# A change to a kernel

A Trainium2 kernel in raw Bass. Each change is traced through the code before it is run; then its result is given, and at the end why.

## The inputs

The reference program's inputs, by name, type and shape:

~~~text
L0_attn_resid: float32 [2, 1024, 128]
L0_attn_norm_w: float32 [128]
L0_attn_skip_w: float32 [256, 128]
L0_attn_in_w: float32 [256, 128]
L0_attn_conv_w: float32 [256, 1, 4]
L0_attn_conv_b: float32 [256]
L0_attn_Wd1: float32 [64, 256]
L0_attn_Wd2_w: float32 [256, 64]
L0_attn_Wd2_b: float32 [256]
L0_attn_WB: float32 [16, 256]
L0_attn_WC: float32 [16, 256]
L0_attn_A_log: float32 [256, 16]
L0_attn_W_D: float32 [256]
L0_attn_out_w: float32 [128, 256]
L0_ffn_Wqkv: float32 [6, 128, 3072]
L0_ffn_q_scale: float32 [6, 64]
L0_ffn_k_scale: float32 [6, 64]
L0_ffn_Wo: float32 [6, 1024, 128]
L0_ffn_ln_g: float32 [6, 128]
L0_ffn_ln_b: float32 [6, 128]
L0_ffn_W1: float32 [6, 128, 682]
L0_ffn_b1: float32 [6, 682]
L0_ffn_W2: float32 [6, 341, 128]
L0_ffn_b2: float32 [6, 128]
L0_c: float32 [2, 128]
L0_wmod: float32 [128, 768]
~~~

## The kernel

This version passes the check below. Parts that the changes do not touch are left out, as marked.

~~~python
from contextlib import ExitStack
import numpy as np
import concourse.bass as bass
from concourse import mybir
F32 = mybir.dt.float32
BF16 = mybir.dt.bfloat16
ALU = mybir.AluOpType
ACT = mybir.ActivationFunctionType
AX = mybir.AxisListType
P = 128
B, L, D = 2, 1024, 128
T = B * L
TILES = T // P
CH = 512
NCH = T // CH
E, N, DDELTA, DCONV = 256, 16, 64, 4
HALVES = E // P
EPS = 1e-5
DEPTH, HEADS, DH, WIN = 6, 16, 64, 32
INNER = HEADS * DH
PAIRS = HEADS // 2
STEP = 256
STEPS = T // STEP
PER_LAYER = PAIRS * STEPS
DI = int(D * 4 * 2 / 3)
MT = [(0, 128), (128, 128), (256, DI - 256)]
PAD = WIN
NEG = -1e30
LN_SCALE = 2.0 ** 16
NVEC = 9
def wait(eng, sem, value):
    if isinstance(value, int) and value <= 0:
        return
    eng.wait_ge(sem, value)
def load_exp_ln(nc, act):
    act.add_instruction(mybir.InstLoadActFuncSet(name=nc.get_next_instruction_name(), act_func_set_id=6))
def stand(eng, sem):
    eng.sem_inc(sem, 1)
def bcast_last(ap, n):
    return ap.unsqueeze(len(ap.shape)).to_broadcast(list(ap.shape) + [n])
def mamba_block(nc, d, keep):
    with ExitStack() as ctx:
        def sb(name, shape, dt=F32):
            return ctx.enter_context(nc.sbuf_tensor(name, shape, dt))
        def sem(name):
            return ctx.enter_context(nc.semaphore(name))
        XT, XRES, XS, MOD, ident, ones, epsc = (keep[k] for k in ("XT", "XRES", "XS", "MOD", "ident", "ones", "epsc"))
        ps = keep["ps"]
        x_in = sb("x_in", [P, TILES, D])
        H1 = sb("H1", [P, T])
        XN = sb("XN", [P, T])
        scr = sb("scr", [P, 10, L])
        XP = sb("XP", [P, HALVES, B, L + DCONV - 1])
        XC = sb("XC", [P, HALVES, T])
        DL = sb("DL", [P, HALVES, T])
        U = sb("U", [P, HALVES, T])
        SK = sb("SK", [P, HALVES, T])
        T1 = sb("T1", [DDELTA, T])
        mid_t = sb("mid_t", [2 * N, T], BF16)
        BCS = sb("BCS", [6 * N, T], BF16)
        SEL = sb("SEL", [6 * N, 2 * N, P], BF16)
# ... lines 62 to 74 left out
        def role(k, c):
            return flat[:, (k * NCH + c) * CH:(k * NCH + c + 1) * CH]
        BCF = U[0:2 * N, 0, :]
        R1 = U[0:2 * N, 1, :]
        AE = [scr[:, 0, :], scr[:, 1, :]]
        BB = [scr[:, 2, :], scr[:, 3, :]]
        DU = [scr[:, 4, :], scr[:, 5, :]]
        HS = [scr[:, 6, :], scr[:, 7, :]]
        HC = [scr[:, 8, :], scr[:, 9, :]]
# ... lines 84 to 98 left out
        y_d, y_g, o_ps, o_h, x_new = (sem(k) for k in ("y_d", "y_g", "o_ps", "o_h", "x_new"))
# ... lines 100 to 109 left out
        def chunk(t, c):
            return t[:, c * CH:(c + 1) * CH]
        def modcol(j, b):
            return MOD[:, j, b:b + 1]
        block = ctx.enter_context(nc.Block())
        @block.sync
        def _(sp):
            sp.dma_start(x_in[:], d["x"]).then_inc(ld_x, 16)
            for dst, src in loads:
                sp.dma_start(dst, src).then_inc(ld_w, 16)
            sp.wait_ge(ld_x, 16)
            sp.wait_ge(ld_w, all_w)
        @block.tensor
        def _(pe):
            def layer_norm(src_ready, mean_sem, cen_sem, sq_sem, var_sem, std_sem):
                for i in range(NCH + 1):
                    if i < NCH:
                        wait(pe, src_ready, i + 1)
                        wait(pe, cen_sem, i - 1)
                        nc.tensor.matmul(ps[:, 2 + i % 2, :], ones[:], chunk(XT, i),
                                         start=True, stop=True).then_inc(mean_sem, 1)
                    if i >= 1:
                        c = i - 1
                        wait(pe, sq_sem, c + 1)
                        wait(pe, std_sem, c - 1)
                        nc.tensor.matmul(ps[:, 4 + c % 2, :], ones[:], role(1, c),
                                         start=True, stop=True).then_inc(var_sem, 1)
            pe.wait_ge(s_id, 1)
            pe.wait_ge(ld_x, 16)
            for c in range(NCH):
                wait(pe, s_xt, c - 1)
                for k in range(CH // P):
                    mm = nc.tensor.transpose(ps[:, c % 2, k * P:(k + 1) * P], x_in[:, c * 4 + k, :], ident[:])
                mm.then_inc(s_xtp, 1)
            pe.wait_ge(ld_w, all_w)
            pe.wait_ge(s_silu_c, 1)
            for j in range(6):
                mm = nc.tensor.matmul(ps[:, 7, j * B:(j + 1) * B], w_mod[:, j * D:(j + 1) * D], cT[:],
                                      start=True, stop=True)
            mm.then_inc(s_mod, 1)
            pe.wait_ge(s_const, 1)
            layer_norm(s_xt, mean_ps, cen, sq, var_ps, std)
            pe.wait_ge(s_mod_sb, 1)
            for c in range(NCH):
                wait(pe, r_sq, c + 1)
                wait(pe, r_std, c - 1)
                nc.tensor.matmul(ps[:, 6 + c % 2, :], ones[:], role(1, c), start=True, stop=True).then_inc(r_ps, 1)
            for c in range(NCH):
                pe.wait_ge(xn, c + 1)
                for k in range(4):
# ... lines 160 to 164 left out
                    nc.tensor.matmul(ps[:, q % 8, :], w[:, (k % 2) * P:(k % 2 + 1) * P], chunk(XN, c),
                                     start=True, stop=True).then_inc(pj_ps, 1)
            pe.wait_ge(pj, 4 * NCH)
            pe.wait_ge(xc, HALVES * B)
            for c in range(NCH):
                for h in range(HALVES):
                    mm = nc.tensor.matmul(ps[0:DDELTA + 2 * N, c, :], w_cat[:, h, :], chunk(XC[:, h, :], c),
                                          start=(h == 0), stop=(h == HALVES - 1))
                mm.then_inc(cat_ps, 1)
            for n in range(NCH * HALVES):
                c, h = n // 2, n % 2
# ... lines 176 to 178 left out
                nc.tensor.matmul(ps[:, 4 + n % 4, :], w_d2[:, h * P:(h + 1) * P], chunk(T1, c),
                                 start=True, stop=True).then_inc(dl_ps, 1)
            def spread(row, bank, b):
                for k in range(2):
                    mm = nc.tensor.matmul(ps[:, bank + k, :], SEL[:, row, :],
                                          BCS[:, b * L + k * CH:b * L + (k + 1) * CH], start=True, stop=True)
                return mm
            def spread_b(b, n):
                wait(pe, b_sb, b * N + n)
                spread(n, 0, b).then_inc(b_ps, 1)
            def state(b, n, first=False, ahead=True, last=False):
                if ahead:
                    spread_b(b, n + 2)
                wait(pe, hc, (b * N + n) * HALVES)
                spread(n + N, 2, b).then_inc(c_ps, 1)
                for h in range(HALVES):
# ... lines 195 to 197 left out
                    for k in range(2):
                        mm = nc.tensor.matmul(ps[:, 4 + 2 * h + k, :], ident[:], HC[h][:, k * CH:(k + 1) * CH],
                                              start=first, stop=last, skip_group_check=True)
                    mm.then_inc(yacc, 1)
            pe.wait_ge(lo, 1)
            pe.wait_ge(s_sel, 4)
# ... lines 204 to 213 left out
            for c in range(NCH):
# ... lines 215 to 217 left out
                for h in range(HALVES):
                    mm = nc.tensor.matmul(ps[:, c, :], w_out[:, h, :], chunk(XC[:, h, :], c),
                                          start=(h == 0), stop=(h == HALVES - 1))
                mm.then_inc(o_ps, 1)
            pe.wait_ge(x_new, NCH)
            layer_norm(x_new, m2_ps, cen2, sq2, v2_ps, std2)
        @block.scalar
        def _(act):
            def layer_norm(cen_sem, sq_sem, var_sem, std_sem):
                for i in range(NCH + 1):
                    if i < NCH:
                        act.wait_ge(cen_sem, i + 1)
                        nc.scalar.activation(role(1, i), role(0, i), ACT.Square).then_inc(sq_sem, 1)
                    if i >= 1:
                        c = i - 1
                        act.wait_ge(var_sem, c + 1)
                        nc.scalar.activation(role(2, c), ps[:, 4 + c % 2, :], ACT.Sqrt,
                                             bias=epsc[:]).then_inc(std_sem, 1)
            act.wait_ge(ld_w, all_w)
            nc.scalar.activation(cT[:], cT[:], ACT.Silu).then_inc(s_silu_c, 1)
            for c in range(NCH):
                act.wait_ge(s_xtp, c + 1)
                nc.scalar.copy(chunk(XT, c), ps[:, c % 2, :]).then_inc(s_xt, 1)
            act.wait_ge(s_const, 1)
            layer_norm(cen, sq, var_ps, std)
# ... lines 243 to 254 left out
            for q in range(4 * NCH):
                c, k = q // 4, q % 4
                act.wait_ge(pj_ps, q + 1)
                if k < 2:
                    dst = XP[:, k, c // 2, DCONV - 1 + (c % 2) * CH:DCONV - 1 + (c % 2 + 1) * CH]
                    nc.scalar.copy(dst, ps[:, q % 8, :]).then_inc(pj, 1)
                else:
                    nc.scalar.activation(chunk(SK[:, k - 2, :], c), ps[:, q % 8, :], ACT.Silu).then_inc(pj, 1)
# ... lines 263 to 268 left out
            for c in range(NCH):
                act.wait_ge(cat_ps, c + 1)
                nc.scalar.copy(chunk(T1, c), ps[0:DDELTA, c, :]).then_inc(t1c, 1)
                nc.scalar.copy(chunk(BCF, c), ps[DDELTA:DDELTA + 2 * N, c, :]).then_inc(bcf, 1)
            NS = NCH * HALVES
            for n in range(NS):
# ... lines 275 to 283 left out
            def copy_b(b, n, par):
                act.wait_ge(b_ps, b * N + n + 1)
                wait(act, du, (b * N + n - 1) * HALVES)
                nc.scalar.copy(BB[par], ps[:, 0:2, :].rearrange("p a b -> p (a b)")).then_inc(b_sb, 1)
            def decay(b, n, h):
                t = (b * N + n) * HALVES + h
                wait(act, scan, t - 1)
                nc.scalar.activation(AE[h], DL[:, h, b * L:(b + 1) * L], ACT.Exp,
                                     scale=a_neg[:, h, bass.ds(n, 1)]).then_inc(ae, 1)
# ... lines 293 to 295 left out
            for b in range(B):
                def two(m, b=b, last=False):
                    for dn in range(2):
                        if not (last and dn == 1):
                            copy_b(b, 2 * m + dn + 1, 1 - dn)
                        for h in range(HALVES):
                            decay(b, 2 * m + dn, h)
# ... lines 303 to 313 left out
        def _(dve):
# ... lines 315 to 350 left out
            G = HALVES * B
# ... lines 352 to 391 left out
            def do_scan(b, n, h):
                t = (b * N + n) * HALVES + h
                dve.wait_ge(ae, t + 1)
                dve.wait_ge(du, t + 1)
                wait(dve, hc, t - 1)
                nc.vector.tensor_tensor_scan(HS[h], AE[h], DU[h], 0.0, ALU.mult, ALU.add).then_inc(scan, 1)
            def do_hc(b, n, h):
                t = (b * N + n) * HALVES + h
                dve.wait_ge(scan, t + 1)
                dve.wait_ge(c_ps, b * N + n + 1)
                wait(dve, yacc, t - 1)
                nc.vector.tensor_tensor(HC[h], HS[h], ps[:, 2:4, :].rearrange("p a b -> p (a b)"),
                                        ALU.mult).then_inc(hc, 1)
            for b in range(B):
                def one(n, b=b):
                    do_scan(b, n, 1)
                    do_hc(b, n, 0)
                    do_scan(b, n + 1, 0)
                    do_hc(b, n, 1)
# ... lines 411 to 423 left out
            for c in range(NCH):
                dve.wait_ge(o_ps, c + 1)
                nc.vector.tensor_tensor(chunk(H1, c), chunk(H1, c), ps[:, c, :], ALU.add).then_inc(o_h, 1)
                dve.wait_ge(o_h, c + 1)
# ... lines 428 to 437 left out
        @block.gpsimd
        def _(pool):
            nc.gpsimd.memset(ident[:], 0.0).then_inc(s_id0, 1)
            pool.wait_ge(s_id0, 1)
            nc.gpsimd.affine_select(out=ident[:], in_=ident[:], compare_op=ALU.not_equal, fill=1.0, base=0,
                                    pattern=[[-1, P]], channel_multiplier=1).then_inc(s_id, 1)
            nc.gpsimd.memset(ones[:], 1.0 / D)
            nc.gpsimd.memset(epsc[:], EPS).then_inc(s_const, 1)
            nc.gpsimd.memset(XP[:, :, :, 0:DCONV - 1], 0.0).then_inc(s_pads, 1)
            nc.gpsimd.memset(XS[:, :, 0:PAD + 1], 0.0).then_inc(s_pads, 1)
            nc.gpsimd.memset(SEL[:], 0.0).then_inc(s_sel, 1)
            for k in range(3):
                pool.wait_ge(s_sel, k + 1)
                nc.gpsimd.affine_select(out=SEL[:], in_=SEL[:], compare_op=ALU.not_equal, fill=1.0, base=-2 * N * k,
                                        pattern=[[-1, 2 * N], [0, P]], channel_multiplier=1).then_inc(s_sel, 1)
            def modulate(z_sem, out, j_scale, j_shift, out_sem):
                for c in range(NCH):
                    pool.wait_ge(z_sem, c + 1)
                    nc.gpsimd.tensor_scalar(chunk(out, c), role(3, c), modcol(j_scale, c // 2), modcol(j_shift, c // 2),
                                            ALU.mult, ALU.add).then_inc(out_sem, 1)
            pool.wait_ge(s_modf, 9)
            modulate(z, H1, 1, 0, hh)
            def drive(b, n, par, h):
                t = (b * N + n) * HALVES + h
                pool.wait_ge(b_sb, b * N + n + 1)
                wait(pool, scan, t - 1)
                nc.gpsimd.tensor_tensor(DU[h], U[:, h, b * L:(b + 1) * L], BB[par], ALU.mult).then_inc(du, 1)
            def gate(b, h):
                pool.wait_ge(y_d, b * HALVES + h + 1)
                v = XC[:, h, b * L:(b + 1) * L]
                nc.gpsimd.tensor_tensor(v, v, SK[:, h, b * L:(b + 1) * L], ALU.mult).then_inc(y_g, 1)
            for b in range(B):
                def two(m, b=b):
                    for dn in range(2):
                        for h in range(HALVES):
                            drive(b, 2 * m + dn, dn, h)
                if b > 0:
                    for h in range(HALVES):
                        gate(b - 1, h)
                pool.wait_ge(u_done, HALVES)
                two(0)
                with pool.Fori(1, N // 2) as m:
                    two(m)
            for h in range(HALVES):
                gate(B - 1, h)
            for c in range(NCH):
                pool.wait_ge(x_new, c + 1)
                nc.gpsimd.tensor_copy(chunk(XRES, c), chunk(XT, c)).then_inc(kept, 1)
            pool.wait_ge(kept, NCH)
            pool.wait_ge(cen2, NCH)
            modulate(z2, XT, 4, 3, h2)
def transformer_block(nc, d, keep):
    with ExitStack() as ctx:
        def sb(name, shape, dt=F32):
            return ctx.enter_context(nc.sbuf_tensor(name, shape, dt))
        def sem(name):
            return ctx.enter_context(nc.semaphore(name))
        XT, XRES, XS, MOD, ident, ones, epsc = (keep[k] for k in ("XT", "XRES", "XS", "MOD", "ident", "ones", "epsc"))
        ps = keep["ps"]
        W = sb("W", [P, PAIRS, 3, P])
        WO = sb("WO", [P, PAIRS, D])
        W1 = sb("W1", [P, 2 * DI])
        W2 = sb("W2", [P, 3, D])
        VEC = sb("VEC", [P, NVEC, DEPTH])
        CUR = sb("CUR", [P, NVEC])
        QKS = sb("QKS", [P, DEPTH, 2, DH])
        QK4 = sb("QK4", [P, 2, 2, DH])
        TC = sb("TC", [P, L // P, 2 * P])
        TS = sb("TS", [P, L // P, 2 * P])
        MASK = sb("MASK", [P, 2, 2, P])
        lnb = sb("lnb", [P, 1])
        QKT = sb("QKT", [P, 2, B, PAD + L])
        V = sb("V", [P, TILES, 4, DH + 1])
        OT = sb("OT", [P, NCH, PAIRS, CH])
        RAW = sb("RAW", [P, 2, 8, DH])
        SQ = sb("SQ", [P, 2, 8, DH])
        PC = sb("PC", [P, 2, 8, DH])
        PS = sb("PS", [P, 2, 8, DH])
        QK = sb("QK", [P, 2, 8, DH])
        SS = sb("SS", [P, 2, 8])
        RN = sb("RN", [P, 2, 8])
        SM = sb("SM", [P, 2, 4, DH])
        MX = sb("MX", [P, 2, 4])
        PR = sb("PR", [P, 2, 2, P])
        PT = sb("PT", [P, 2, 2, P])
        RC = sb("RC", [P, 2, 4])
        ON = sb("ON", [P, 2, 4, DH])
        OUT = sb("OUT", [P, TILES, D])
        ld_c = sem("ld_c")
        w_qkv, w_tab, w_o, w_1, w_2 = (sem(k) for k in ("w_qkv", "w_tab", "w_o", "w_1", "w_2"))
        (qkv_ps, raw, sq, v_cp, ss, prods, ssm, lns, rn, rot, qk, qkT_ps, qkT, s_ps, sm, mx, sub, pr, pT_ps, pT, o_ps,
         rc, on, oT_ps, oT) = (sem("a_" + k) for k in (
             "qkv_ps", "raw", "sq", "v_cp", "ss", "prods", "ssm", "lns", "rn", "rot", "qk", "qkT_ps", "qkT", "s_ps", "sm",
             "mx", "sub", "pr", "pT_ps", "pT", "o_ps", "rc", "on", "oT_ps", "oT"))
        (cur, q4, tabs, wo_ps, x1, xs_top, xs_bot, mean_ps, cen, fsq, var_ps, std, rstd, z, xg, w1_ps, gel, hid,
         w2_ps, x2, ns_top, ns_bot) = (sem("f_" + k) for k in (
             "cur", "q4", "tabs", "wo_ps", "x1", "xs_top", "xs_bot", "mean_ps", "cen", "sq", "var_ps", "std",
             "rstd", "z", "xg", "w1_ps", "gel", "hid", "w2_ps", "x2", "ns_top", "ns_bot"))
        fin, fT_ps, fcp, stored = (sem(k) for k in ("fin", "fT_ps", "fcp", "stored"))
        paced_pe = sem("paced_pe")
        s_ones, s_lnb, s_vz = sem("s_ones"), sem("s_lnb"), sem("s_vz")
        NCONST = 5 + 3
        qkv_dram = d["Wqkv"].rearrange("l p (t i m) -> l p i t m", t=3, i=PAIRS)
        wo_dram = d["Wo"].rearrange("l (i p) m -> l p i m", p=P)
        def tokens(c):
            return slice(c * CH, (c + 1) * CH)
        def xs_cols(c):
            return XS[:, c // 2, PAD + (c % 2) * CH:PAD + (c % 2 + 1) * CH]
        def scratch(c, k):
            return OT[:, c, k, :]
        block = ctx.enter_context(nc.Block())
        @block.sync
        def _(sp):
            sp.wait_ge(s_vz, 1)
            sp.dma_start(VEC[:, 0:3, :], d["vec3"]).then_inc(ld_c, 16)
            for part in range(2):
                for m, (lo_, size) in enumerate(MT):
                    sp.dma_start(VEC[0:size, 3 + 3 * part + m, :],
                                 d["b1T"][part * DI + lo_:part * DI + lo_ + size, :]).then_inc(ld_c, 16)
            sp.dma_start(QKS[:], d["qks"]).then_inc(ld_c, 16)
            sp.dma_start(MASK[:].rearrange("p a b c -> p (a b c)"), d["mask"]).then_inc(ld_c, 16)
            def load_pair(l, i):
                sp.dma_start(W[:, i, :, :], qkv_dram[l, :, i]).then_inc(w_qkv, 16)
            def load_tables():
                sp.dma_start(TC[:], d["tcos"]).then_inc(w_tab, 16)
                sp.dma_start(TS[:], d["tsin"]).then_inc(w_tab, 16)
            def load_w1(l):
                sp.dma_start(W1[:], d["W1"][l]).then_inc(w_1, 16)
            def load_w2(l):
                sp.dma_start(W2[:, 0:2, :], d["W2"][l, 0:256, :].rearrange("(k p) m -> p k m", p=P)).then_inc(w_2, 16)
                sp.dma_start(W2[0:DI - 256, 2, :], d["W2"][l, 256:DI, :]).then_inc(w_2, 16)
            load_tables()
            for i in range(PAIRS):
                load_pair(0, i)
            sp.dma_start(WO[:], wo_dram[0]).then_inc(w_o, 16)
            load_w1(0)
            load_w2(0)
            with sp.Fori(1, DEPTH) as l:
                with sp.Fori(0, PAIRS) as i:
                    sp.wait_ge(qkv_ps, (l - 1) * PER_LAYER + i * STEPS + STEPS)
                    load_pair(l, i)
                sp.wait_ge(prods, l * PER_LAYER)
                load_tables()
                sp.wait_ge(wo_ps, l * NCH)
                sp.dma_start(WO[:], wo_dram[l]).then_inc(w_o, 16)
                sp.wait_ge(w1_ps, l * NCH * 3)
                load_w1(l)
                sp.wait_ge(w2_ps, l * NCH)
                load_w2(l)
            for c in range(NCH):
                sp.wait_ge(fcp, c + 1)
                sp.dma_start(d["out"][:, 4 * c:4 * c + 4, :], OUT[:, 4 * c:4 * c + 4, :]).then_inc(stored, 16)
            sp.wait_ge(stored, 16 * NCH)
            sp.wait_ge(w_qkv, 16 * PAIRS * DEPTH)
            sp.wait_ge(w_tab, 32 * DEPTH)
            sp.wait_ge(w_o, 16 * DEPTH)
            sp.wait_ge(w_1, 16 * DEPTH)
            sp.wait_ge(w_2, 32 * DEPTH)
        class Step:
            def __init__(self, eng, l, i, s, lag, head, tail):
                self.eng, self.head = eng, head
                self.before = s - lag
                self.on = not (head and s < lag) and not (tail and s >= lag)
                self.s = (s - lag) % STEPS
                self.pair = i + (s - lag) // STEPS
                self.n = l * PER_LAYER + i * STEPS + (s - lag)
                self.par = (s - lag) % 2
            def made(self, sem):
                self.eng.wait_ge(sem, self.n + 1)
            def freed(self, sem, ago):
                if not (self.head and self.before < ago):
                    self.eng.wait_ge(sem, self.n - ago + 1)
        def layer_steps(eng, l, run, between=()):
            for s in range(STEPS):
                run(0, s, True, False)
            with eng.Fori(1, PAIRS) as i:
                for s in range(STEPS):
                    run(i, s, False, False)
            for s in range(5):
                run(PAIRS, s, False, True)
                if s < len(between):
                    between[s]()
        def slot_quad(j):
            return (j % 4) // 2, (j // 4) * 2 + j % 2
        @block.tensor
        def _(pe):
            with pe.Fori(0, DEPTH) as l:
                def run(i, s, head, tail):
                    def at(lag):
                        return Step(pe, l, i, s, lag, head, tail)
                    t = at(0)
                    if t.on:
                        if s == 0 and head:
                            pe.wait_ge(w_qkv, 16 * PAIRS * (l + 1))
                            pe.wait_ge(ns_top, NCH * l + 1)
                            pe.wait_ge(ns_bot, NCH * l + 1)
                        t.freed(v_cp, 1)
                        b, j0 = s // 4, (s % 4) * STEP
                        wp = W[:, 0, :, :] if head else W[:, i, :, :]
                        for k in range(2):
                            c0 = PAD + j0 + k * P
                            nc.tensor.matmul(ps[:, k, 0:3 * P], XS[:, b, c0:c0 + P],
                                             wp.rearrange("p t m -> p (t m)"), start=True, stop=True)
                            mm = nc.tensor.matmul(ps[:, k, 3 * P:4 * P], XS[:, b, c0 - WIN:c0 - WIN + P],
                                                  wp[:, 2, :], start=True, stop=True)
                        mm.then_inc(qkv_ps, 1)
                    t = at(4)
                    if t.on:
                        t.made(pr)
                        at(5).freed(oT, 1)
                        for h in range(2):
                            mm = nc.tensor.transpose(ps[:, 3, h * P:(h + 1) * P], PR[:, t.par, h, :], ident[:])
                        mm.then_inc(pT_ps, 1)
                    t = at(3)
                    if t.on:
                        t.made(qkT)
                        t.freed(sm, 1)
                        stand(pe, paced_pe)
                        b, j0 = t.s // 4, (t.s % 4) * STEP
                        for h in range(2):
                            for j in range(8):
                                slot, quad = slot_quad(j)
                                c0 = PAD + j0 + j * WIN
                                o = slot * DH
                                mm = nc.tensor.matmul(ps[32 * quad:32 * quad + 32, 4 + h, o:o + DH],
                                                      QKT[DH * h:DH * h + DH, 0, b, c0:c0 + WIN],
                                                      QKT[DH * h:DH * h + DH, 1, b, c0 - WIN:c0 + WIN],
                                                      start=True, stop=True)
                        mm.then_inc(s_ps, 1)
                    av = at(4)
                    def values(slot):
                        for h in range(2):
                            for j in range(8):
                                if slot_quad(j)[0] != slot:
                                    continue
                                quad = slot_quad(j)[1]
                                r = slice(64 * slot, 64 * slot + 64)
                                q = j % 4
                                mm = nc.tensor.matmul(
                                    ps[32 * q:32 * q + 32, 6 + av.par, ((j // 4) * 2 + h) * (DH + 1):((j // 4) * 2 + h + 1) * (DH + 1)],
                                    PT[r, av.par, h, 32 * quad:32 * quad + 32],
                                    V[r, 2 * av.s + j // 4, 2 * (1 - j % 2) + h, :], start=True, stop=True)
                        return mm
                    if av.on:
                        if av.head and av.before == 0:
                            pe.wait_ge(s_ones, 2)
                        av.made(pT)
                        av.made(v_cp)
                        av.freed(on, 2)
                        stand(pe, paced_pe)
                        values(0)
                    t = at(2)
                    if t.on:
                        t.made(qk)
                        t.freed(qkT, 1)
                        for x in range(2):
                            for k in range(2):
                                src = QK[:, t.par, :, :].rearrange("p (k x h) d -> p k x (h d)", k=2, x=2)[:, k, x, :]
                                mm = nc.tensor.transpose(ps[:, 2, (x * 2 + k) * P:(x * 2 + k + 1) * P], src, ident[:])
                        mm.then_inc(qkT_ps, 1)
                    t = at(5)
                    if t.on:
                        t.made(on)
                        if tail:
                            t.freed(oT, 1)
                        for k in range(2):
                            src = ON[:, t.par, :, :].rearrange("p (k h) d -> p k (h d)", k=2)[:, k, :]
                            mm = nc.tensor.transpose(ps[:, 3, 2 * P + k * P:2 * P + (k + 1) * P], src, ident[:])
                        mm.then_inc(oT_ps, 1)
                    if av.on:
                        values(1).then_inc(o_ps, 1)
                def out_proj(c):
                    if c == 0:
                        pe.wait_ge(w_o, 16 * (l + 1))
                        pe.wait_ge(v_cp, PER_LAYER * (l + 1))
                    if c < 2:
                        pe.wait_ge(oT, PER_LAYER * (l + 1) - STEPS + 2 * (c + 1))
                    if c == 2:
                        pe.wait_ge(oT, PER_LAYER * (l + 1))
                        pe.wait_ge(on, PER_LAYER * (l + 1))
                    if c >= 2:
                        pe.wait_ge(x1, NCH * l + c - 1)
                    for k in range(PAIRS):
                        mm = nc.tensor.matmul(ps[:, c % 2, :], WO[:, k, :], OT[:, c, k, :],
                                              start=(k == 0), stop=(k == PAIRS - 1))
                    mm.then_inc(wo_ps, 1)
                def mean(c):
                    pe.wait_ge(xs_top, NCH * l + c + 1)
                    pe.wait_ge(xs_bot, NCH * l + c + 1)
                    if c >= 1:
                        pe.wait_ge(cen, NCH * l + c)
                    nc.tensor.matmul(ps[:, 2, :], ones[:], xs_cols(c), start=True, stop=True).then_inc(mean_ps, 1)
                def var(c):
                    pe.wait_ge(fsq, NCH * l + c + 1)
                    if c >= 1:
                        pe.wait_ge(std, NCH * l + c)
                    nc.tensor.matmul(ps[:, 3, :], ones[:], scratch(c, 1), start=True, stop=True).then_inc(var_ps, 1)
                def up(c):
                    if c == 0:
# ... lines 737 to 739 left out
                    for m, (m0, size) in enumerate(MT):
                        if 3 * c + m >= 2:
                            pe.wait_ge(hid, 3 * NCH * l + 3 * c + m - 1)
                        bank = (3 * c + m) % 2
                        nc.tensor.matmul(ps[0:size, 4 + bank, :], W1[:, m0:m0 + size], scratch(c, 3),
                                         start=True, stop=True)
                        nc.tensor.matmul(ps[0:size, 6 + bank, :], W1[:, DI + m0:DI + m0 + size], scratch(c, 3),
                                         start=True, stop=True).then_inc(w1_ps, 1)
                def down(c):
                    if c == 0:
                        pe.wait_ge(w_2, 32 * (l + 1))
                    if c >= 2:
                        pe.wait_ge(x2, NCH * l + c - 1)
                    pe.wait_ge(hid, 3 * NCH * l + 3 * c + 3)
                    for m, (m0, size) in enumerate(MT):
                        mm = nc.tensor.matmul(ps[:, c % 2, :], W2[0:size, m, :], scratch(c, 4 + m)[0:size, :],
                                              start=(m == 0), stop=(m == 2))
                    mm.then_inc(w2_ps, 1)
                layer_steps(pe, l, run, (lambda: out_proj(0), lambda: out_proj(1)))
                mean(0)
# ... lines 760 to 776 left out
            for c in range(NCH):
                pe.wait_ge(fin, c + 1)
                for k in range(4):
                    mm = nc.tensor.transpose(ps[:, 4 + c, k * P:(k + 1) * P], XT[:, c * CH + k * P:c * CH + (k + 1) * P],
                                             ident[:])
                mm.then_inc(fT_ps, 1)
        @block.scalar
        def _(act):
            act.wait_ge(s_lnb, 1)
            act.sem_inc(ns_top, 1)
            with act.Fori(0, DEPTH) as l:
                load_exp_ln(nc, act)
                def run(i, s, head, tail):
                    def at(lag):
                        return Step(act, l, i, s, lag, head, tail)
                    qkv = ps[:, 0:2, :]
                    t = at(1)
                    if t.on:
                        t.made(ssm)
                        nc.scalar.activation(SS[:, t.par, :], SS[:, t.par, :], ACT.Ln, scale=LN_SCALE).then_inc(lns, 1)
                    t = at(4)
                    if t.on:
                        t.made(pT_ps)
                        t.freed(o_ps, 2)
                        nc.scalar.copy(PT[:, t.par, :, :].rearrange("p h q -> p (h q)"),
                                       ps[:, 3, 0:2 * P]).then_inc(pT, 1)
                    t = at(1)
                    if t.on:
                        t.made(lns)
                        t.freed(qk, 2)
                        nc.scalar.activation(RN[:, t.par, :], SS[:, t.par, :], ACT.Exp, scale=-0.5,
                                             bias=lnb[:]).then_inc(rn, 1)
                    t = at(0)
                    if t.on:
                        t.made(qkv_ps)
                        t.freed(prods, 2)
                        nc.scalar.copy(RAW[:, t.par, :, :].rearrange("p (k a) d -> p k (a d)", k=2),
                                       qkv[:, :, 0:2 * P]).then_inc(raw, 1)
                        t.freed(o_ps, 8)
                        nc.scalar.copy(V[:, 2 * t.s:2 * t.s + 2, :, 0:DH],
                                       qkv[:, :, 2 * P:4 * P].rearrange("p k (a d) -> p k a d", d=DH)).then_inc(v_cp, 1)
                        t.made(raw)
                        t.freed(ss, 2)
                        nc.scalar.activation(SQ[:, t.par, :, :], RAW[:, t.par, :, :], ACT.Square).then_inc(sq, 1)
                    t = at(2)
                    if t.on:
                        t.made(qkT_ps)
                        t.freed(s_ps, 7)
                        b, c0 = t.s // 4, PAD + (t.s % 4) * STEP
                        nc.scalar.copy(QKT[:, :, b, c0:c0 + STEP],
                                       ps[:, 2, :].rearrange("p (x c) -> p x c", x=2)).then_inc(qkT, 1)
                    t = at(5)
                    if t.on:
                        t.made(oT_ps)
                        col = (t.s % 2) * STEP
                        nc.scalar.copy(OT[:, t.s // 2, t.pair, col:col + STEP], ps[:, 3, 2 * P:4 * P]).then_inc(oT, 1)
                    t = at(3)
                    if t.on:
                        t.made(sub)
                        t.freed(pT_ps, 2)
                        nc.scalar.activation(PR[:, t.par, :, :].rearrange("p h q -> p (h q)"),
                                             SM[:, t.par, :, :].rearrange("p a d -> p (a d)"), ACT.Exp).then_inc(pr, 1)
                layer_steps(act, l, run)
                def top(c, ready, made):
                    act.wait_ge(ready, NCH * l + c + 1)
                    nc.scalar.copy(xs_cols(c)[0:D // 2, :], XT[0:D // 2, tokens(c)]).then_inc(made, 1)
                def square(c):
                    act.wait_ge(cen, NCH * l + c + 1)
                    nc.scalar.activation(scratch(c, 1), scratch(c, 0), ACT.Square).then_inc(fsq, 1)
                def deviation(c):
                    act.wait_ge(var_ps, NCH * l + c + 1)
                    nc.scalar.activation(scratch(c, 2), ps[:, 3, :], ACT.Sqrt, bias=epsc[:]).then_inc(std, 1)
                def affine(c):
                    act.wait_ge(z, NCH * l + c + 1)
                    nc.scalar.activation(scratch(c, 3), scratch(c, 7), ACT.Identity, scale=CUR[:, 0:1],
                                         bias=CUR[:, 1:2]).then_inc(xg, 1)
                def gelu(c):
                    for m, (m0, size) in enumerate(MT):
                        act.wait_ge(w1_ps, 3 * NCH * l + 3 * c + m + 1)
                        dst = scratch(c, (7, 0, 1)[m])[0:size, :]
                        nc.scalar.activation(dst, ps[0:size, 6 + (3 * c + m) % 2, :], ACT.Gelu,
                                             bias=CUR[0:size, 6 + m:7 + m]).then_inc(gel, 1)
# ... lines 859 to 883 left out
            for c in range(NCH):
                act.wait_ge(fT_ps, c + 1)
                nc.scalar.copy(OUT[:, 4 * c:4 * c + 4, :].rearrange("p k m -> p (k m)"), ps[:, 4 + c, :]).then_inc(fcp, 1)
        @block.vector
        def _(dve):
            dve.wait_ge(ld_c, 16 * 9)
            dve.sem_inc(ns_bot, 1)
            with dve.Fori(0, DEPTH) as l:
                dve.wait_ge(ns_bot, NCH * l + 1)
                nc.vector.tensor_copy(CUR[:], VEC[:, :, l]).then_inc(cur, 1)
                def run(i, s, head, tail):
                    def at(lag):
                        return Step(dve, l, i, s, lag, head, tail)
                    t = at(5)
                    if t.on:
                        t.made(o_ps)
                        o = ps[:, 6 + t.par, 0:4 * (DH + 1)].rearrange("p (a d) -> p a d", d=DH + 1)
                        t.freed(on, 2)
# ... lines 902 to 907 left out
                    if t.on:
# ... lines 909 to 916 left out
                        nc.vector.tensor_tensor(PS[:, t.par, :, :].rearrange("p (k a) d -> p k (a d)", k=2), src,
                                                TS[:, k0:k0 + 2, :], ALU.mult).then_inc(prods, 1)
                    t = at(3)
                    if t.on:
# ... lines 921 to 923 left out
                        nc.vector.scalar_tensor_tensor(
                            SM[:, t.par, :, :].rearrange("p (h a) d -> p h (a d)", h=2),
                            ps[:, 4:6, 0:P], float(np.sqrt(DH)), MASK[:, first, :, :],
                            ALU.mult, ALU.add).then_inc(sm, 1)
                        t.made(sm)
                        t.freed(sub, 2)
                        nc.vector.tensor_reduce(MX[:, t.par, :], SM[:, t.par, :, :], AX.X, ALU.max).then_inc(mx, 1)
                    t = at(0)
                    if t.on:
                        t.made(sq)
                        t.freed(rn, 2)
                        nc.vector.tensor_reduce(SS[:, t.par, :], SQ[:, t.par, :, :], AX.X, ALU.add).then_inc(ss, 1)
                        t.made(ss)
                        nc.vector.tensor_scalar(SS[:, t.par, :], SS[:, t.par, :], 1e-24, None, ALU.max).then_inc(ssm, 1)
                layer_steps(dve, l, run)
                def add_attn(c):
                    dve.wait_ge(wo_ps, NCH * l + c + 1)
                    nc.vector.tensor_tensor(XT[:, tokens(c)], XT[:, tokens(c)], ps[:, c % 2, :],
                                            ALU.add).then_inc(x1, 1)
                def late(c, ready, made):
                    dve.wait_ge(ready, NCH * l + c + 1)
                    n = CH - c % 2
                    nc.vector.tensor_copy(XS[D // 2:D, c // 2, PAD + 1 + (c % 2) * CH:PAD + 1 + (c % 2) * CH + n],
                                          XT[D // 2:D, c * CH:c * CH + n]).then_inc(made, 1)
                def centre(c):
                    dve.wait_ge(xs_top, NCH * l + c + 1)
                    dve.wait_ge(xs_bot, NCH * l + c + 1)
                    dve.wait_ge(mean_ps, NCH * l + c + 1)
                    nc.vector.tensor_tensor(scratch(c, 0), xs_cols(c), ps[:, 2, :], ALU.subtract).then_inc(cen, 1)
                def normal(c):
                    dve.wait_ge(std, NCH * l + c + 1)
                    nc.vector.reciprocal(scratch(c, 2), scratch(c, 2)).then_inc(rstd, 1)
                    dve.wait_ge(rstd, NCH * l + c + 1)
                    dve.wait_ge(cen, NCH * l + c + 1)
                    nc.vector.tensor_tensor(scratch(c, 7), scratch(c, 0), scratch(c, 2), ALU.mult).then_inc(z, 1)
                def hidden(c):
                    for m, (m0, size) in enumerate(MT):
                        dve.wait_ge(gel, 3 * NCH * l + 3 * c + m + 1)
                        nc.vector.scalar_tensor_tensor(
                            scratch(c, 4 + m)[0:size, :], ps[0:size, 4 + (3 * c + m) % 2, :], CUR[0:size, 3 + m:4 + m],
                            scratch(c, (7, 0, 1)[m])[0:size, :], ALU.add, ALU.mult).then_inc(hid, 1)
                def add_ffn(c):
                    dve.wait_ge(w2_ps, NCH * l + c + 1)
                    nc.vector.scalar_tensor_tensor(XT[:, tokens(c)], ps[:, c % 2, :], CUR[:, 2:3], XT[:, tokens(c)],
                                                   ALU.add, ALU.add).then_inc(x2, 1)
# ... lines 969 to 983 left out
                normal(3)
                dve.wait_ge(cur, l + 1)
                dve.wait_ge(xs_top, NCH * (l + 1))
                dve.wait_ge(xs_bot, NCH * (l + 1))
                hidden(0)
                hidden(1)
                add_ffn(0)
                late(0, x2, ns_bot)
                hidden(2)
                add_ffn(1)
                late(1, x2, ns_bot)
                hidden(3)
                add_ffn(2)
                late(2, x2, ns_bot)
                add_ffn(3)
                late(3, x2, ns_bot)
            for c in range(NCH):
                dve.wait_ge(ns_top, NCH * DEPTH + 1)
                dve.wait_ge(ns_bot, NCH * DEPTH + 1)
                nc.vector.scalar_tensor_tensor(XT[:, tokens(c)], XT[:, tokens(c)], MOD[:, 5, c // 2:c // 2 + 1],
                                               XRES[:, tokens(c)], ALU.mult, ALU.add).then_inc(fin, 1)
        @block.gpsimd
        def _(pool):
            nc.gpsimd.memset(VEC[:], 0.0).then_inc(s_vz, 1)
            nc.gpsimd.memset(V[:, :, :, DH:DH + 1], 1.0).then_inc(s_ones, 1)
            nc.gpsimd.memset(QKT[:, :, :, 0:PAD], 0.0).then_inc(s_ones, 1)
            nc.gpsimd.memset(lnb[:], float(np.log(LN_SCALE) / 2)).then_inc(s_lnb, 1)
            pool.wait_ge(ld_c, 16 * 9)
            with pool.Fori(0, DEPTH) as l:
                for h in range(2):
                    ins = nc.gpsimd.tensor_copy(QK4[:, :, h, :], QKS[:, l, :, :])
                ins.then_inc(q4, 1)
                pool.wait_ge(q4, l + 1)
                pool.wait_ge(w_tab, 32 * (l + 1))
                for tab in (TC, TS):
                    nc.gpsimd.tensor_tensor(tab[:], tab[:],
                                            QK4[:].rearrange("p x h d -> p (x h d)").unsqueeze(1).to_broadcast([P, L // P, 2 * P]),
                                            ALU.mult).then_inc(tabs, 1)
                def run(i, s, head, tail):
                    def at(lag):
                        return Step(pool, l, i, s, lag, head, tail)
                    t = at(1)
                    if t.on:
                        t.made(prods)
                        t.freed(qkT_ps, 2)
                        hd = DH // 2
                        nc.gpsimd.tensor_tensor(QK[:, t.par, :, 0:hd], PC[:, t.par, :, 0:hd], PS[:, t.par, :, hd:DH],
                                                ALU.add)
                        nc.gpsimd.tensor_tensor(QK[:, t.par, :, hd:DH], PC[:, t.par, :, hd:DH], PS[:, t.par, :, 0:hd],
                                                ALU.add).then_inc(rot, 1)
                    t = at(3)
                    if t.on:
                        t.made(mx)
                        nc.gpsimd.tensor_tensor(SM[:, t.par, :, :], SM[:, t.par, :, :],
                                                bcast_last(MX[:, t.par, :], DH), ALU.subtract).then_inc(sub, 1)
                    t = at(1)
                    if t.on:
                        t.made(rot)
                        t.made(rn)
                        nc.gpsimd.tensor_tensor(QK[:, t.par, :, :], QK[:, t.par, :, :], bcast_last(RN[:, t.par, :], DH),
                                                ALU.mult).then_inc(qk, 1)
                layer_steps(pool, l, run)
def adaln_kernel(nc, d):
    with ExitStack() as ctx:
        def sb(name, shape, dt=F32):
            return ctx.enter_context(nc.sbuf_tensor(name, shape, dt))
        keep = {
            "XT": sb("XT", [P, T]),
            "XRES": sb("XRES", [P, T]),
            "XS": sb("XS", [P, B, PAD + L]),
            "MOD": sb("MOD", [P, 6, B]),
            "ident": sb("ident", [P, P]),
            "ones": sb("ones", [P, P]),
            "epsc": sb("epsc", [P, 1]),
            "ps": ctx.enter_context(nc.psum_tensor("ps", [P, 8, CH], F32)),
# ... lines 1059 to 1061 left out
def rotary_tables():
# ... lines 1063 to 1066 left out
    base = ((half + np.float32(0.4 * DH)) / np.float32(1.4 * DH)).astype(np.float32)
    power = (t - L // 2) / (WIN // 2)
    scale = (base[None, :].astype(np.float64) ** power[:, None].astype(np.float64)).astype(np.float32)
    cos, sin = np.cos(freqs), np.sin(freqs)
# ... lines 1071 to 1078 left out
def score_mask():
    q = np.arange(P)[:, None] % WIN
    c = np.arange(2 * WIN)[None, :]
    ok = (c >= q) & (c <= q + WIN)
    m = np.where(ok, 0.0, NEG).astype(np.float32)
    m = np.broadcast_to(m[:, None, None, None, :], (P, 2, 2, 2, 2 * WIN)).copy()
    m[0:WIN, 1, :, 0, 0:WIN] = NEG
    return m.reshape(P, -1)
def kernel(**inputs):
    import concourse.bacc as _bacc
    from concourse import mybir as _mybir
    from concourse.bass_utils import run_bass_kernel_spmd as _run
    nc = _bacc.Bacc("TRN2", target_bir_lowering=False, num_devices=1)
    arrays = {}
    def give(name, a):
        a = np.ascontiguousarray(a)
        arrays["in_" + name] = a
        return nc.dram_tensor("in_" + name, a.shape, _mybir.dt.from_np(a.dtype), kind="ExternalInput").ap()
# ... lines 1097 to 1100 left out
    def halves(v):
        return v.reshape(HALVES, P, -1).transpose(1, 0, 2)
# ... lines 1103 to 1126 left out
    d["out"] = nc.dram_tensor("out", (TILES, P, D), F32, kind="ExternalOutput").ap().rearrange("n p m -> p n m")
# ... lines 1128 to 1131 left out
~~~

## The check

Each version is built for the chip and then run in the instruction-level simulator with its race detector on. The run must end, and the outputs must be finite and agree with the reference within bounds. A version can fail by a data race, a semaphore race, a deadlock, NaN or inf, wrong values, a read of memory that it has not written, or a refusal by the build. The simulator fills memory that was never written with NaN and refuses most reads of bytes that still belong to an earlier tile. The race detector takes semaphore waits and drains, with what follows from them, as order. Queue order serves between TensorE's matmuls and transposes, except in the row-tile case below; on another engine it does not order a compute instruction's write after an earlier compute instruction's read, whatever the distance. It also counts as data races, when nothing orders them, two engines on one PSUM bank and 32-partition quadrant, reads included; two matmuls from different row tiles of one tiling mode into one bank and quadrant; and two Pool instructions in which different Q7 cores both read or both write the same 16 partitions, the cores being counted from each operand's start partition. A wait on an engine's compute instruction covers its earlier compute instructions. Most reads of SBUF or PSUM bytes last written under another tensor's name are refused, padding included.

## Change 1, to the kernel above

~~~diff
--- before.py
+++ after.py
@@ -535,7 +535,8 @@
              "rstd", "z", "xg", "w1_ps", "gel", "hid", "w2_ps", "x2", "ns_top", "ns_bot"))
         fin, fT_ps, fcp, stored = (sem(k) for k in ("fin", "fT_ps", "fcp", "stored"))
         paced_pe = sem("paced_pe")
-        s_ones, s_lnb, s_vz = sem("s_ones"), sem("s_lnb"), sem("s_vz")
+        s_ones, s_lnb, s_vz, s_v0 = sem("s_ones"), sem("s_lnb"), sem("s_vz"), sem("s_v0")
+        v_sh = sem("v_sh")
         NCONST = 5 + 3
         qkv_dram = d["Wqkv"].rearrange("l p (t i m) -> l p i t m", t=3, i=PAIRS)
         wo_dram = d["Wo"].rearrange("l (i p) m -> l p i m", p=P)
@@ -572,8 +573,17 @@
             sp.dma_start(WO[:], wo_dram[0]).then_inc(w_o, 16)
             load_w1(0)
             load_w2(0)
+            def shift_values(l, i):
+                for s in range(STEPS):
+                    sp.wait_ge(v_cp, l * PER_LAYER + i * STEPS + (s + 1))
+                    k0 = 2 * s
+                    k1 = k0 if s % (STEPS // B) else k0 + 1
+                    sp.dma_start(V[WIN:P, k0:k0 + 2, 2:4, :], V[0:P - WIN, k0:k0 + 2, 0:2, :]).then_inc(v_sh, 16)
+                    sp.dma_start(V[0:WIN, k1:k0 + 2, 2:4, :], V[P - WIN:P, k1 - 1:k0 + 1, 0:2, :]).then_inc(v_sh, 16)
+            sp.wait_ge(s_ones, 1)
             with sp.Fori(1, DEPTH) as l:
                 with sp.Fori(0, PAIRS) as i:
+                    shift_values(l - 1, i)
                     sp.wait_ge(qkv_ps, (l - 1) * PER_LAYER + i * STEPS + STEPS)
                     load_pair(l, i)
                 sp.wait_ge(prods, l * PER_LAYER)
@@ -584,10 +594,13 @@
                 load_w1(l)
                 sp.wait_ge(w2_ps, l * NCH)
                 load_w2(l)
+            with sp.Fori(0, PAIRS) as i:
+                shift_values(DEPTH - 1, i)
             for c in range(NCH):
                 sp.wait_ge(fcp, c + 1)
                 sp.dma_start(d["out"][:, 4 * c:4 * c + 4, :], OUT[:, 4 * c:4 * c + 4, :]).then_inc(stored, 16)
             sp.wait_ge(stored, 16 * NCH)
+            sp.wait_ge(v_sh, 32 * PER_LAYER * DEPTH)
             sp.wait_ge(w_qkv, 16 * PAIRS * DEPTH)
             sp.wait_ge(w_tab, 32 * DEPTH)
             sp.wait_ge(w_o, 16 * DEPTH)
@@ -636,10 +649,8 @@
                         wp = W[:, 0, :, :] if head else W[:, i, :, :]
                         for k in range(2):
                             c0 = PAD + j0 + k * P
-                            nc.tensor.matmul(ps[:, k, 0:3 * P], XS[:, b, c0:c0 + P],
-                                             wp.rearrange("p t m -> p (t m)"), start=True, stop=True)
-                            mm = nc.tensor.matmul(ps[:, k, 3 * P:4 * P], XS[:, b, c0 - WIN:c0 - WIN + P],
-                                                  wp[:, 2, :], start=True, stop=True)
+                            mm = nc.tensor.matmul(ps[:, k, 0:3 * P], XS[:, b, c0:c0 + P],
+                                                  wp.rearrange("p t m -> p (t m)"), start=True, stop=True)
                         mm.then_inc(qkv_ps, 1)
                     t = at(4)
                     if t.on:
@@ -682,7 +693,7 @@
                         if av.head and av.before == 0:
                             pe.wait_ge(s_ones, 2)
                         av.made(pT)
-                        av.made(v_cp)
+                        pe.wait_ge(v_sh, 32 * av.n + 32)
                         av.freed(on, 2)
                         stand(pe, paced_pe)
                         values(0)
@@ -812,9 +823,9 @@
                         t.freed(prods, 2)
                         nc.scalar.copy(RAW[:, t.par, :, :].rearrange("p (k a) d -> p k (a d)", k=2),
                                        qkv[:, :, 0:2 * P]).then_inc(raw, 1)
-                        t.freed(o_ps, 8)
-                        nc.scalar.copy(V[:, 2 * t.s:2 * t.s + 2, :, 0:DH],
-                                       qkv[:, :, 2 * P:4 * P].rearrange("p k (a d) -> p k a d", d=DH)).then_inc(v_cp, 1)
+                        t.freed(o_ps, 7)
+                        nc.scalar.copy(V[:, 2 * t.s:2 * t.s + 2, 0:2, 0:DH],
+                                       qkv[:, :, 2 * P:3 * P].rearrange("p k (a d) -> p k a d", d=DH)).then_inc(v_cp, 1)
                         t.made(raw)
                         t.freed(ss, 2)
                         nc.scalar.activation(SQ[:, t.par, :, :], RAW[:, t.par, :, :], ACT.Square).then_inc(sq, 1)
@@ -1005,6 +1016,8 @@
         @block.gpsimd
         def _(pool):
             nc.gpsimd.memset(VEC[:], 0.0).then_inc(s_vz, 1)
+            nc.gpsimd.memset(V[0:WIN, 0:TILES:L // P, 2:4, :], 0.0).then_inc(s_v0, 1)
+            pool.wait_ge(s_v0, 1)
             nc.gpsimd.memset(V[:, :, :, DH:DH + 1], 1.0).then_inc(s_ones, 1)
             nc.gpsimd.memset(QKT[:, :, :, 0:PAD], 0.0).then_inc(s_ones, 1)
             nc.gpsimd.memset(lnb[:], float(np.log(LN_SCALE) / 2)).then_inc(s_lnb, 1)
~~~

### Trace

1. The diff, hunk by hunk.
 - Semaphores `s_v0` and `v_sh` are added.
 - SP gains `shift_values(l, i)`: per step one `v_cp` wait, then two SBUF-to-SBUF DMAs from `V[..., 0:2, :]` to `V[..., 2:4, :]`, each adding 16 to `v_sh`. SP also gains a wait `s_ones >= 1`.
 - It is called for every pair in the layer loop, then once more for layer `DEPTH - 1`. A final wait is `v_sh >= 32 * PER_LAYER * DEPTH`.
 - PE loses the matmul into columns `3*P:4*P` of banks 0 and 1.
 - PE replaces `av.made(v_cp)` by `pe.wait_ge(v_sh, 32 * av.n + 32)`.
 - ACT copies only `2*P:3*P` into `V[..., 0:2, 0:DH]`, with `t.freed(o_ps, 7)` in place of 8.
 - Pool zeroes `V[0:WIN, 0:TILES:L // P, 2:4, :]` before the ones memset.

2. Do the copies reproduce the removed product? STEPS = 8, STEPS // B = 4, L // P = 8. The old code projected tokens 32 earlier into slots 2:4.
 - s=0: k0=0, k1=1. The first DMA moves partitions 0..95 of tiles 0,1 to 32..127. The second moves partitions 96..127 of tile 0 to 0..31 of tile 1. Tile 0's first 32 rows stay zero.
 - s=3: k0=k1=6. The second DMA takes tiles 5,6 into tiles 6,7.
 - s=4: k0=8, k1=9, so tile 8, the start of batch 1, keeps its zeros.
 - s=7: tiles 13,14 go to 14,15.
 The source and destination counts agree each time. The zero memset selects tiles 0 and 8. `XS[:, :, 0:PAD + 1]` is zeroed, so the old product on the pad was zero too. The values agree.

3. Is the ones column right under the shift? The source `0:2, :` spans 65 elements, column DH included. Pool writes zero, waits `s_v0`, then writes 1.0 to column DH everywhere. SP waits `s_ones >= 1`; the first increment is the V memset's. The copies therefore carry ones, and the kept rows hold 0 with 1 in column DH. ACT writes only `0:DH`. PE waits `s_ones >= 2` before its first value matmul. Every byte has a writer.

4. Are the DMA operands legal? Partitions come from dim 0 (96 or 32 of them), and later dims stay inside a row. Each inner run is 2*65 elements. Source and destination are both F32 SBUF, so there is no cast or transpose. Sources use slots 0:2 and destinations 2:4, so no bytes overlap within a DMA. The descriptors number a few hundred, far under 65,535. Nothing is refused here.

5. Can ACT overwrite a source still being read? ACT at step n rewrites tiles of step n-8. Those tiles are read by the DMAs of step n-8 and, for tile k0-1, by the second DMA of step n-7. `freed(o_ps, 7)` waits for o_ps >= n-6, meaning the values of step n-7 are done. In the intended count those values need `v_sh >= 32*(n-7)+32`, so the lag of 7 fits if that count really proves DMAs 0..n-7 finished. Whether it does is left to step 7.

6. Does anything wait for ever? At head s=7, ACT waits o_ps >= 64l+1. PE issues that increment at its step 4, which needs `v_sh >= 32*64l + 32`. SP issues the first two DMAs once v_cp >= 64l+1, produced at ACT step 0. Within SP, `shift_values(l-1, i)` comes before `load_pair(l, i)`, and its waits need only layer l-1 progress. The loads of layer l-1 were issued beforehand: layer 0 before the loop, later ones in the previous trip. After `load_w2(l)`, SP returns for layer l. For the last layer, `shift_values(DEPTH - 1, i)` follows the loop. The total is 8*8*6 = 384 steps times 32, or 12288, matching the final wait. No cycle appears.

7. What does `v_sh >= 32 * av.n + 32` prove? For n=0 the threshold is 32. SP issues DMAs 0a and 0b after v_cp >= 1, then immediately waits v_cp >= 2 and issues 1a and 1b. No line in `shift_values` waits for `v_sh`. PE reaches the values of step 0 in its s=4 block. Before it, PE at s=1 through s=4 has issued qkv for steps 1 to 4, and ACT's v_cp can reach 4 or 5 without any value matmul: `freed(o_ps, 7)` is skipped while s < 7. So SP may have 0a, 0b, 1a, 1b, 2a, 2b and further pairs in flight, all adding to `v_sh`.
 The Trainium skill's DMA page states that a DMA's 16 increments come from engines that finish independently, that completion is not FIFO per issuing engine, and that two in-flight DMAs on one semaphore can let an intermediate threshold pass before the earlier one lands. For example, 0a gives 16, 0b gives 10, and 1a gives 6: the count is 32 while six engines of 0b have not written.

8. Does another line close that? Asking v_cp first gives no help, since it precedes the DMA. `av.made(pT)` concerns the probability path and does not touch SP. The queue order of SP's DMAs is no completion order. The k of the DMAs differs at s=0 or s=4 too: the second destination's slowest dim is 32 partitions and the first's is 96, both allowing 16, so each has independent completions. The suspicion stands.

9. Middle trip, n=20: the threshold is 672. SP can issue steps 21..24 as soon as v_cp permits. ACT's `freed(o_ps, 7)` at step 24 asks for o_ps >= 18, and nothing holds SP back until step 20 lands. The same ambiguity occurs. Last, n=383: 12288 is the full total, so that wait is exact, as is SP's closing wait.

10. Contrast with the older DMA semaphores, as a test of the reading. `w_qkv` is waited at 16*PAIRS*(l+1), the full amount issued so far, and the next layer's loads follow a `qkv_ps` produced after that wait. `w_tab` is followed by `prods` in the same way. `stored` and `ld_c` are waited only at totals. `v_sh` is the one waited at intermediate counts with successors issued.

11. Consequences and the remaining places. PE's V reads may meet unfinished DMA writes, and the ACT reuse argument of step 5 loses its proof. Both follow from the same weak count. In PSUM, ACT now reads only columns `0:3*P` of banks 0 and 1, all written by the kept matmul, and `mm.then_inc(qkv_ps, 1)` still fires after k=1. `out_proj` keeps its `v_cp` wait. Some of ACT's and DVE's `run` neighbourhoods are left out in part, but the `v_sh` lines are all printed.

12. Weighing. Arithmetic, initialisation, operand legality and liveness hold. The fault is met at the first value matmuls of layer 0: a wait on `v_sh` that increments of different outstanding DMAs can satisfy. It shows from the structure of issue and wait, even if timing happens to land the bytes in order. The data race on V is its consequence and ranks second. The forecast is a semaphore race on `v_sh`.

Verdict before the run: it fails with a semaphore race (chance of passing: 7 in 100).

### Result

The version failed with a semaphore race.

~~~text
SemaphoreRace: PE (I-1565) waits for semaphore $231 v_sh >= 32, which can be met by SP (I-1312) (incremented it to 16), SP (I-1313) (incremented it to 32) and also by SP (I-1327) (incremented it to 112), SP (I-1328) (incremented it to 128): on hardware the wait may pass after either.
~~~

## Trying a fix

Step 7 found this fault. PE's `v_sh >= 32` intends step 0's DMAs, I-1312 and I-1313 (16, 32); I-1327 and I-1328 (112, 128) are the seventh and eighth, step 3's pair. SP must order each pair after the previous pair's full count.

~~~diff
--- before.py
+++ after.py
@@ -581,4 +581,5 @@
                     sp.dma_start(V[WIN:P, k0:k0 + 2, 2:4, :], V[0:P - WIN, k0:k0 + 2, 0:2, :]).then_inc(v_sh, 16)
                     sp.dma_start(V[0:WIN, k1:k0 + 2, 2:4, :], V[P - WIN:P, k1 - 1:k0 + 1, 0:2, :]).then_inc(v_sh, 16)
+                    sp.wait_ge(v_sh, 32 * (l * PER_LAYER + i * STEPS + (s + 1)))
             sp.wait_ge(s_ones, 1)
             with sp.Fori(1, DEPTH) as l:
~~~

After step n, SP waits for 32(n+1), exactly all increments issued so far. The next pair is therefore ordered after the counted ones, which makes PE's equal threshold exact and restores the proof for `freed(o_ps, 7)`. Both calls of `shift_values` are covered. The wait needs only DMAs already issued, so it adds no cycle. The remaining risk is a hidden V hazard; layer edges are ordered through PE's last value waits and queue. Chance of passing: 88 in 100.

The patched version passed the check.

The run confirms that SP's wait after each pair removes the semaphore race and that no second fault shows in the check; it was not run on a chip. The patch cures the fault while keeping one semaphore. It gives up any overlap between successive pairs, and `load_pair` now waits for step 7's pair as well. A semaphore for each in-flight pair, waited for in full before reuse, would be another place to mend.

## Why change 1 failed

The rule comes from the check and the Trainium skill's DMA page: on a semaphore raised only by DMAs, as `v_sh` is, an increment that a wait does not count must be ordered after that wait or after the increments that it counts, and DMAs in flight together finish independently. Before the change, ACT wrote all of `V[..., 0:DH]` from PSUM and PE waited `av.made(v_cp)`, a count raised by one engine's copies in order.

A chip could be harmed too: the page reports stale reads observed on trn2, in one test program, when two DMAs in flight shared a semaphore. For this kernel that is not run.

The trace in hindsight. The trace's forecast was right. Step 7 decided it, with the example 16 + 10 + 6 = 32, and step 9 rightly carried it to the middle trips.

One side remark is false. Step 8 says "The k of the DMAs differs at s=0 or s=4 too"; the slowest dims there are 96 and 32 partitions, so k is 16 for each.

The other numbers recount: 672 for n=20, o_ps >= 18 at step 24, 384 steps, 12288. No deciding step rested on omitted lines. The data race on V that step 12 ranked second was not reported. The patched version keeps the shift arithmetic, the zero memset and `freed(o_ps, 7)`, and passes with them, which settles those doubts for the check.

To carry over. When a change adds a stream of DMAs counted on one semaphore, check at each intermediate wait whether every later DMA on it is ordered after that wait or after the increments that the wait counts. If one is ordered after neither, the count does not prove that the earlier DMAs have landed. A later DMA that is ordered after the counted increments may be in flight at the wait, as in the patched version. To mend it, make the issuing engine wait for the full count before it starts the next, let the next DMA be issued only after the consumer's wait, or give each in-flight slot its own semaphore and wait for its full count before reuse.
